# A change to a kernel

A Trainium2 kernel in raw Bass. Each change is traced through the code before it is run; then its result is given, and at the end why.

## The inputs

The reference program's inputs, by name, type and shape:

~~~text
x: float32 [32, 32, 256]
itok_B_1_198: int32 [32]
itok_Bx257_0_4111: int32 [32, 257]
itok_B_37_3939: int32 [32]
L0_cond_weights: float32 [200, 32, 32]
L1_cond_Wq: float32 [256, 256]
L1_cond_Wk: float32 [128, 256]
L1_cond_Wv: float32 [128, 256]
L1_cond_Wo: float32 [256, 256]
L1_cond_q_norm_scale: float32 [32]
L1_cond_k_norm_scale: float32 [32]
L1_cond_k_blocks: float32 [4112, 4, 16, 32]
L1_cond_v_blocks: float32 [4112, 4, 16, 32]
~~~

## The kernel

This version passes the check below. Parts that the changes do not touch are left out, as marked.

~~~python
from contextlib import ExitStack
import numpy as np
import concourse.bass as bass
from concourse import mybir
P = 128
B, C, T = 32, 32, 256
S = 200
H, G, HD = 8, 4, 32
H2 = H // G
BLOCK, WINDOW, NBLK = 16, 128, 257
NPHYS = 16 * NBLK
THETA, EPS = 10000.0, 1e-06
SCALE = 256.0 ** -0.5
QB = P // C
NQ = B // QB
ROWS = B * C
QUAD = 32
MS = WINDOW // BLOCK
EN = 3
NE = EN * B
KEYS = (MS + EN) * BLOCK
TAIL = EN * BLOCK
BH = P // MS
UNITS = B // 2
HALF = 4
KV = 2 * G * HD
BROW = BLOCK * KV
BIG = 8192.0
MASKED = 1e30
PI = float(np.float32(np.pi))
INV_2PI = float(np.float32(1 / (2 * np.pi)))
MAGIC = 1.5 * 2.0 ** 23
# ... lines 33 to 36 left out
ALU = mybir.AluOpType
ACT = mybir.ActivationFunctionType
X = mybir.AxisListType.X
def two_pi_parts():
    parts, rest = [], 2 * np.pi
    for _ in range(2):
        scale = 2.0 ** (11 - np.floor(np.log2(rest)))
        part = np.floor(rest * scale) / scale
        parts.append(float(part))
        rest -= part
    return parts + [float(np.float32(rest))]
CONST_COLS = {
# ... lines 49 to 69 left out
SPREAD_COLS = 3 * P
FIRST_CONSTS = 9
SECOND_CONSTS = 14
def const_slices():
    out, at = {}, 0
    for name, n in CONST_COLS.items():
        out[name] = slice(at, at + n)
        at += n
    return out, at
# ... lines 79 to 108 left out
def mask_constants():
    return np.zeros((1, 1), np.float32), np.zeros((1, 1), np.float32)
def build(nc, x, cond, kv_len, tables_len, cond_w, w_qkv, w_o, q_scale, k_scale, kv_rows,
# ... lines 112 to 114 left out
    tail_image = nc.dram_tensor("tail_image", (NE, BROW), F32, kind="Internal").ap()
    with ExitStack() as ctx:
        def sb(name, shape, dt=F32):
            return ctx.enter_context(nc.sbuf_tensor(name, shape, dt))
        def sem(name):
            return ctx.enter_context(nc.semaphore(name))
        cst = sb("cst", [P, width - SPREAD_COLS])
        at_cst = {name: slice(w.start - SPREAD_COLS, w.stop - SPREAD_COLS) for name, w in where.items()}
        def const(name, rows=slice(0, P)):
            return cst[rows, at_cst[name]]
        ident = const("ident")
# ... lines 126 to 141 left out
        KVt = sb("KVt", [P, BROW])
# ... lines 143 to 151 left out
        kvr_f = sb("kvr_f", [P, 2, B])
        from_b = sb("from_b", [P, B, EN], F16)
        key_b = sb("key_b", [P, B, EN], F16)
        entry_diag = sb("entry_diag", [NE, NE])
        entry_b = sb("entry_b", [P, NE])
# ... lines 157 to 159 left out
        idx_rep = sb("idx_rep", [P, 3], I32)
        row_pick = sb("row_pick", [NE, 2, NQ * EN])
        own_sel = sb("own_sel", [P, 2, NQ, EN])
        own = sb("own", [P, 2, NQ])
        lost = sb("lost", [P, NQ])
        dest_f = sb("dest_f", [P, NQ])
        idx_dest = sb("idx_dest", [P, NQ], I32)
        kvu = sb("kvu", [P, UNITS])
        lo = sb("lo", [P, UNITS])
        hi = sb("hi", [P, UNITS])
        first_key = sb("first_key", [P, UNITS])
        middle = sb("middle", [P, UNITS])
        reach = sb("reach", [P, UNITS])
        mask = sb("mask", [P, UNITS, KEYS], BF16)
        away = mask[:, :, :].bitcast(F16)
        posf = sb("posf", [P, NQ])
# ... lines 176 to 178 left out
        w1p = sb("w1p", [P, 2, HD])
        wneg = sb("wneg", [P, 2, HD // 2])
        cosw = sb("cosw", [P, 2, NQ, HD])
        sinw = sb("sinw", [P, 2, NQ, HD])
        x1 = sb("x1", [P, NQ, T])
        x1T = sb("x1T", [P, NQ, 2, P])
        ssk = sb("ssk", [P, NQ, G])
        ssq = sb("ssq", [P, NQ, H])
        rk1 = sb("rk1", [P, HALF, G, HD])
        rk2 = sb("rk2", [P, HALF, G, HD])
        newkv = sb("newkv", [P, NQ, KV])
        q_cos = x_sb
        q_sin = sb("q_sin", [P, NQ, H * HD])
        q_scale_rows = sb("q_scale_rows", [P, UNITS, G])
        V1 = sb("V1", [P, B, G * HD])
        V2 = sb("V2", [P, B, G * HD])
        KT = sb("KT", [P, B, KEYS])
        QT = sb("QT", [P, B, H2, C])
        Sm = sb("Sm", [P, 2, G, KEYS])
        nmax = sb("nmax", [P, UNITS, G])
        esum = sb("esum", [P, UNITS, G])
        rsum = sb("rsum", [P, UNITS, G])
        Pm = sb("Pm", [P, 3, G, KEYS])
        PT2 = sb("PT2", [P, 2, G, P])
        def reused(t, at, shape):
            flat = t.rearrange("p b h t -> p (b h t)") if len(t.shape) == 4 else t
            n = int(np.prod(shape))
            names = "abc"[:len(shape)]
            return flat[:, at:at + n].rearrange(f"p ({' '.join(names)}) -> p {' '.join(names)}",
                                                **dict(zip(names, shape)))
        PT1 = reused(newkv[:, :, :].rearrange("p j n -> p (j n)"), 0, (2, G, P))
        oT = reused(newkv[:, :, :].rearrange("p j n -> p (j n)"), 2 * G * P, (2, H2, P))
        spread_kv = KT[0:B, 6:9, :].rearrange("p b k -> p (b k)")[:, 0:SPREAD_COLS]
        wsel = KT[0:B, 0:6, :].rearrange("p b k -> p (b k)")[:, 0:C * C]
        turned = KT[0:B, 9:15, :].rearrange("p b k -> p (b k)")[:, 0:C * C].rearrange("c (b d) -> c b d", b=B)
        beats, later = (reused(QT[:, :, :, :], k * NQ * NE // 2, (NQ * NE // 2,)).bitcast(F16).rearrange(
            "p (j n) -> p j n", j=NQ) for k in range(2))
        sqk = reused(Sm[:, :, :, :], 0, (NQ, G, HD))
        sqq = reused(Pm[:, :, :, :], 0, (NQ, H, HD))
        bank = [ctx.enter_context(nc.psum_tensor(f"bank{i}", [P, 512], F32)) for i in range(8)]
        def two_tiles(i):
            return bank[i][:, :].rearrange("p (j n) -> p j n", j=2)
        ps_slots = bank[5][:, 0:3]
        ps_entry = bank[7][:, 0:NE]
        ps_rows = bank[6][:, 0:2 * NQ * EN]
        ps_S = bank[0:4]
        ps_PT1, ps_PT2 = bank[4], bank[5]
        ps_oT = bank[6][:, 0:2 * P]
        ps_y = bank[7][:, 0:T]
        l_kvcol, l_spread, l_kvrow, l_condcol, l_cst1, l_cst2, l_cst3, l_wq, l_wkv, l_wo, l_scale = (
# ... lines 229 to 244 left out
        values_here = [sem(f"values_here{q}") for q in range(NQ)]
# ... lines 246 to 253 left out
        mask_done = sem("mask_done")
        pad_zero = sem("pad_zero")
        diag_done = sem("diag_done")
        entry_ps = sem("entry_ps")
# ... lines 258 to 273 left out
        q_rms_done = sem("q_rms_done")
        q_read = sem("q_read")
        qrow_done = sem("qrow_done")
        x1_ps = sem("x1_ps")
        x1_done = sem("x1_done")
        qt_ps = sem("qt_ps")
        qt_done = sem("qt_done")
        kt_ps = sem("kt_ps")
        kt_act = sem("kt_act")
        kt_dve = sem("kt_dve")
        s_ps = [sem(f"s_ps{g}") for g in range(G)]
        masked_done = sem("masked_done")
        exp_done = sem("exp_done")
        rsum_done = sem("rsum_done")
        norm_done = sem("norm_done")
        pt1_ps = sem("pt1_ps")
        pt2_ps = sem("pt2_ps")
        pt1_done = sem("pt1_done")
        pt2_done = sem("pt2_done")
        ot_ps = sem("ot_ps")
        ot_done = sem("ot_done")
        y_ps = sem("y_ps")
        y_done = sem("y_done")
        y_stored = sem("y_stored")
        def every_partition(row, n):
            return row.rearrange("(a n) -> a n", a=1).to_broadcast([P, n])
        def half(g):
            return slice(HALF * g, HALF * (g + 1))
        wqkv_rows = w_qkv.rearrange("(k p) n -> p k n", p=P)
        table_cells = tables_len.rearrange("b (n a) -> (b n) a", a=1)
        cache_blocks = kv_rows.rearrange("(n o) f -> n (o f)", o=BLOCK)
        image_rows = tail_image.rearrange("n (o f) -> (n o) f", f=KV)
        KT_ACT = (0, 2, 4, 6)
        def copy_keys(copy, n):
            o = BLOCK // 4 * (n % 4)
            if 4 <= n < 8:
                return copy(KT[:, :, WINDOW:].rearrange("p b (e o) -> p b e o", o=BLOCK)[:, :, :, o:o + 4],
                            bank[min(n, 7)][:, 0:4 * NE].rearrange("p (o b e) -> p b e o", o=4, e=EN))
            batches = slice(BH * (n // 8), BH * (n // 8 + 1))
            return copy(KT[:, batches, 0:WINDOW].rearrange("p b (s o) -> p b s o", o=BLOCK)[:, :, :, o:o + 4],
                        bank[min(n, 7)][:, :].rearrange("p (o b s) -> p b s o", o=4, s=MS))
        block = ctx.enter_context(nc.Block())
        @block.sync
        def _(sp):
            x_rows = x.rearrange("(j p) f -> p j f", p=P)
            sp.dma_start(kv_col[:, :], kv_len.rearrange("(b a) -> b a", a=1)).then_inc(l_kvcol, 16)
            sp.dma_start(spread_kv, consts[0:B, where["spread_kv"]]).then_inc(l_spread, 16)
            for g in range(2):
                sp.dma_start(x_sb[:, half(g), :], x_rows[:, half(g), :]).then_inc(l_x[g], 16)
            sp.dma_start(wqkv_sb[:, :, H * HD:], wqkv_rows[:, :, H * HD:]).then_inc(l_wkv, 16)
            sp.dma_start(wqkv_sb[:, :, 0:H * HD], wqkv_rows[:, :, 0:H * HD]).then_inc(l_wq, 16)
            sp.wait_ge(tails_here, 16)
            sp.dma_start(tail_image, KVt[0:NE, :]).then_inc(tails_stored, 16)
            sp.dma_start(wo_sb[:, :, :], w_o.rearrange("(k p) n -> p k n", p=P)).then_inc(l_wo, 16)
            def cells(t):
                return t.rearrange("s (o f) -> s o f", f=KV)[:, :, G * HD:]
            def place_values(q):
                if q == 0:
                    sp.wait_ge(tails_again, 16)
                    sp.wait_ge(pad_zero, 2)
                if q % (NQ // 2) == 0:
                    sp.wait_ge(mains_here[q // (NQ // 2)], 16)
                    sp.wait_ge(mains_again[q // (NQ // 2)], 16)
                for b in range(QB * q, QB * (q + 1)):
                    at = MS * (b % BH)
                    sp.dma_start(V1[:, b, :], cells(KVm[at:at + MS, b // BH, :])).then_inc(values_here[q], 16)
                    sp.dma_start(V2[0:TAIL, b, :], cells(KVt[EN * b:EN * (b + 1), :])).then_inc(values_here[q], 16)
            for q in range(NQ):
                place_values(q)
            out_rows = out.rearrange("(j p) f -> p j f", p=P)
            for q in range(NQ):
                sp.wait_ge(y_done, q + 1)
                sp.dma_start(out_rows[:, q, :], x1[:, q, :]).then_inc(y_stored, 16)
            sp.wait_ge(y_stored, 16 * NQ)
        @block.gpsimd
        def _(pool):
            def pick(i):
                return bass.IndirectOffsetOnAxis(ap=i, axis=0)
            pool.wait_ge(l_condcol, 16)
            pool.indirect_dma_start(wsel[:, :], None, cond_w, pick(cond_col[:, 0:1]),
                                    bounds_check=S - 1, oob_is_err=False).then_inc(wsel_here, 16)
            pool.wait_ge(idx_table_done, 1)
            pool.indirect_dma_start(blk_i[0:NE, 2:3], None, table_cells, pick(idx_table[0:NE, 2:3]),
                                    bounds_check=B * (NBLK + 1) - 1, oob_is_err=False).then_inc(blk_tail_here, 16)
            for h in range(2):
                pool.indirect_dma_start(blk_i[:, h:h + 1], None, table_cells, pick(idx_table[:, h:h + 1]),
                                        bounds_check=B * (NBLK + 1) - 1, oob_is_err=False).then_inc(blk_main_here, 16)
            pool.wait_ge(blk_tail_here, 16)
            pool.indirect_dma_start(KVt[0:NE, :], None, cache_blocks, pick(blk_i[0:NE, 2:3]),
                                    bounds_check=NPHYS - 1, oob_is_err=False).then_inc(tails_here, 16)
            pool.wait_ge(blk_main_here, 32)
            pool.wait_ge(tails_here, 16)
            for h in range(2):
                pool.indirect_dma_start(KVm[:, h, :], None, cache_blocks, pick(blk_i[:, h:h + 1]),
                                        bounds_check=NPHYS - 1, oob_is_err=False).then_inc(mains_here[h], 16)
            pool.wait_ge(idx_dest_done, 1)
            pool.wait_ge(tails_stored, 16)
            for j in range(NQ):
                if j % HALF == 0:
                    pool.wait_ge(newk_done, j // HALF + 1)
                if j % 2 == 0:
                    pool.wait_ge(newv_done, j // 2 + 1)
                pool.indirect_dma_start(image_rows, pick(idx_dest[:, j:j + 1]), newkv[:, j, :], None,
                                        bounds_check=NE * BLOCK - 1, oob_is_err=False).then_inc(new_stored, 16)
            pool.wait_ge(new_stored, 16 * NQ)
            pool.wait_ge(idx_rep_done, 1)
            pool.indirect_dma_start(KVt[0:NE, :], None, tail_image, pick(idx_rep[0:NE, 2:3]),
                                    bounds_check=NE - 1, oob_is_err=False).then_inc(tails_again, 16)
            pool.wait_ge(mains_here[0], 16)
            pool.indirect_dma_start(KVm[:, 0, :], None, tail_image, pick(idx_rep[:, 0:1]),
                                    bounds_check=NE - 1, oob_is_err=False).then_inc(mains_again[0], 16)
            pool.wait_ge(mains_here[1], 16)
            pool.indirect_dma_start(KVm[:, 1, :], None, tail_image, pick(idx_rep[:, 1:2]),
                                    bounds_check=NE - 1, oob_is_err=False).then_inc(mains_again[1], 16)
            for u in range(UNITS):
                pool.wait_ge(rsum_done, u + 1)
                nc.gpsimd.tensor_tensor(
                    Pm[:, u % 3, :, :], Pm[:, u % 3, :, :],
                    rsum[:, u, :].rearrange("p (g a) -> p g a", a=1).to_broadcast([P, G, KEYS]),
                    ALU.mult).then_inc(norm_done, 1)
        @block.scalar
        def _(act):
            sizes = list(CONST_COLS.values())
            lead, first, second = (sum(sizes[:n]) for n in (1, FIRST_CONSTS, SECOND_CONSTS))
            act.dma_start(cond_col[:, :], cond.rearrange("(b a) -> b a", a=1)).then_inc(l_condcol, 16)
            act.dma_start(cst[:, 0:first - lead], consts[:, lead:first]).then_inc(l_cst1, 16)
            act.dma_start(kv_row[:, :], every_partition(kv_len, B)).then_inc(l_kvrow, 16)
            act.dma_start(cst[:, first - lead:second - lead], consts[:, first:second]).then_inc(l_cst2, 16)
            act.dma_start(cst[:, second - lead:], consts[:, second:]).then_inc(l_cst3, 16)
            act.dma_start(nscale[:, 0, :], every_partition(q_scale, HD)).then_inc(l_scale, 16)
            act.dma_start(nscale[:, 1, :], every_partition(k_scale, HD)).then_inc(l_scale, 16)
            act_steps = [0]
            def act_step(ins):
                act_steps[0] += 1
                ins.then_inc(act_own, 1)
            def act_sync():
                act.wait_ge(act_own, act_steps[0])
            nc.scalar.memzero(PT2[:, :, :, :].rearrange("p s g m -> p (s g m)")).then_inc(pad_zero, 1)
            nc.scalar.memzero(V2[:, :, :].rearrange("p b d -> p (b d)")).then_inc(pad_zero, 1)
            act.wait_ge(l_kvrow, 16)
            act.wait_ge(l_cst1, 16)
            plus, minus = (const("magic")[:, k:k + 1] for k in range(2))
            for c in range(QB):
                rows = slice(QUAD * c, QUAD * (c + 1))
                nc.scalar.activation(posf[rows, :], kv_row[rows, c:B:QB], ACT.Identity,
                                     bias=const("row_t", rows)).then_inc(pos_done, 1)
            act.wait_ge(pos_done, QB)
            for j in range(NQ):
                act_step(nc.scalar.activation(
                    ang[:, :, j, :],
                    const("inv_freq").rearrange("p (k f) -> p k f", k=1).to_broadcast([P, 2, HD // 2]),
                    ACT.Copy, scale=posf[:, j:j + 1]))
            act_sync()
            act_step(nc.scalar.activation(turns[:, 1, :, :], ang[:, 1, :, :], ACT.Identity, scale=INV_2PI,
                                          bias=const("quarter")))
# ... lines 429 to 432 left out
            nc.scalar.activation(turns[:, :, :, :], turns[:, :, :, :], ACT.Identity, bias=minus
                                 ).then_inc(turns_done, 1)
            act.wait_ge(trig_arg, 1)
            nc.scalar.activation(trig[:, :, :, :], ang[:, :, :, :], ACT.Sin).then_inc(trig_done, 1)
            act.wait_ge(x1T_ps, QB)
            for g in range(2):
                for i in range(QB):
                    nc.scalar.copy(x1T[:, half(g), :, QUAD * i:QUAD * (i + 1)].rearrange("p j k d -> p (j k) d"),
                                   bank[i][:, 256 * g:256 * (g + 1)].rearrange("p (n d) -> p n d", d=C)
                                   ).then_inc(x1T_done, 1)
            def split_kv(k):
                act.wait_ge(kv_ps, k + 1)
                nc.scalar.activation(sqk[:, 2 * k:2 * k + 2, :, :],
                                     two_tiles(4 + k)[:, :, 0:G * HD].rearrange("p j (h d) -> p j h d", d=HD),
                                     ACT.Square).then_inc(k_sq_done, 1)
                nc.scalar.copy(newkv[:, 2 * k:2 * k + 2, G * HD:], two_tiles(4 + k)[:, :, G * HD:]
                               ).then_inc(newv_done, 1)
            def root(rms, g, summed, done):
                act.wait_ge(summed, g + 1)
                nc.scalar.activation(rms[:, half(g), :], rms[:, half(g), :], ACT.Sqrt,
                                     bias=const("eps"), scale=1.0 / HD).then_inc(done, 1)
# ... lines 454 to 458 left out
            root(ssk, 1, k_ss_done, k_rms_done)
            act.wait_ge(limits_done, 2)
            act.wait_ge(l_cst3, 16)
            for u in range(UNITS):
                nc.scalar.activation(away[:, u, :], const("keys"), ACT.Abs, bias=middle[:, u:u + 1]
                                     ).then_inc(away_done, 1)
            for k in range(NQ // 2):
                act.wait_ge(qp_ps, k + 1)
                nc.scalar.activation(sqq[:, 2 * k:2 * k + 2, :, :],
                                     two_tiles(k).rearrange("p j (h d) -> p j h d", d=HD),
                                     ACT.Square).then_inc(q_sq_done, 1)
            for k in range(NQ // 2):
                act.wait_ge(x1_ps, k + 1)
                nc.scalar.copy(x1[:, 2 * k:2 * k + 2, :].rearrange("p j f -> p (j f)"), bank[4 + k][:, :]
                               ).then_inc(x1_done, 1)
            for k in range(NQ // 2):
                act.wait_ge(qt_ps, k + 1)
                nc.scalar.copy(QT[:, 8 * k:8 * (k + 1), :, :],
                               bank[4 + k][:, :].rearrange("p (h b t) -> p b h t", h=H2, b=8)).then_inc(qt_done, 1)
            act.wait_ge(q_ss_done, 2)
            for i in range(QB):
                for h in range(H2):
                    src = slice(QUAD * i, QUAD * (i + 1))
                    to = slice(64 * (i % 2) + QUAD * h, 64 * (i % 2) + QUAD * (h + 1))
                    nc.scalar.activation(q_scale_rows[to, i // 2:UNITS:2, :], ssq[src, :, G * h:G * (h + 1)],
                                         ACT.Sqrt, bias=const("eps", src), scale=1.0 / HD).then_inc(q_rms_done, 1)
            def place_keys(n):
                act.wait_ge(kt_ps, n + 1)
                copy_keys(nc.scalar.copy, n).then_inc(kt_act, 1)
            for n in KT_ACT:
                place_keys(n)
            def exps(u):
                for g in range(G):
                    act.wait_ge(masked_done, G * u + g + 1)
                    if u >= 3 and g == 0:
                        act.wait_ge(pt1_ps, u - 2)
                        act.wait_ge(pt2_ps, u - 2)
                    nc.scalar.activation(Pm[:, u % 3, g, :], Sm[:, u % 2, g, :], ACT.Exp, scale=-1.0,
                                         bias=nmax[:, u, g:g + 1], accum_out=esum[:, u, g:g + 1]
                                         ).then_inc(exp_done, 1)
            def copy_pt1(u):
                act.wait_ge(pt1_ps, u + 1)
                if u >= 2:
                    act.wait_ge(ot_ps, u - 1)
                nc.scalar.copy(PT1[:, u % 2, :, :].rearrange("p g m -> p (g m)"), ps_PT1[:, :]).then_inc(pt1_done, 1)
            for n in range(UNITS + 2):
                if n < UNITS:
                    exps(n)
                if n < 4:
                    place_keys(8 + n)
                if n >= 2:
                    copy_pt1(n - 2)
        @block.vector
        def _(dve):
            steps = [0]
            def step(ins):
                steps[0] += 1
                ins.then_inc(dve_own, 1)
            def sync():
                dve.wait_ge(dve_own, steps[0])
            def link(ins):
                step(ins)
                sync()
# ... lines 522 to 531 left out
            link(nc.vector.transpose(turned.rearrange("c b d -> c d b"),
                                     wsel.rearrange("b (c d) -> b d c", c=C)))
            for i in range(QB):
                nc.vector.tensor_tensor(
                    wcd[QUAD * i:QUAD * (i + 1), :, :], turned[:, i:B:QB, :],
                    const("eye32", slice(0, C)).rearrange("p (a d) -> p a d", a=1).to_broadcast([C, NQ, C]), ALU.add
                ).then_inc(wcd_done, 1)
            dve.wait_ge(l_kvrow, 16)
# ... lines 540 to 543 left out
            def per_entry(t):
                return t.rearrange("p (b a) -> p b a", a=1).to_broadcast([P, B, EN])
# ... lines 546 to 549 left out
            for par in range(2):
# ... lines 551 to 553 left out
                step(nc.vector.tensor_scalar(first_key[rows, :], kvr_f[rows, 1, par:B:2], -float(BLOCK),
                                             float(WINDOW), ALU.mult, ALU.add))
            dve.wait_ge(pos_done, QB)
            step(nc.vector.tensor_copy(pos_i[:, :], posf[:, :]))
            link(nc.vector.tensor_scalar(kvj_i[:, :], posf[:, :], const("row_t"), None, ALU.subtract))
# ... lines 559 to 573 left out
            def per_tile_entry(t):
                return t.rearrange("p (j a) -> p j a", a=1).to_broadcast([P, NQ, NE])
            def entries(t):
                return t.rearrange("p (a n) -> p a n", a=1).to_broadcast([P, NQ, NE])
# ... lines 578 to 595 left out
            nc.vector.tensor_scalar(entry_diag[:, :], const("ident", slice(0, NE))[:, 0:NE], blk_f[0:NE, 2:3], None,
                                    ALU.mult).then_inc(diag_done, 1)
# ... lines 598 to 639 left out
            def per_tile(w):
                return w.rearrange("p (a f) -> p a f", a=1).to_broadcast([P, NQ, nh])
            def rotation_tables(part):
                for at in (0, nh):
                    step(nc.vector.tensor_tensor(cosw[:, part, :, at:at + nh], trig[:, 1, :, :],
                                                 per_tile(w1p[:, part, at:at + nh]), ALU.mult))
                step(nc.vector.tensor_tensor(sinw[:, part, :, 0:nh], trig[:, 0, :, :],
                                             per_tile(wneg[:, part, :]), ALU.mult))
                link(nc.vector.tensor_tensor(sinw[:, part, :, nh:], trig[:, 0, :, :],
                                             per_tile(w1p[:, part, 0:nh]), ALU.mult))
            def table(t, part, tile, at, n, heads):
                return t[:, part, tile:tile + 2, at:at + n].rearrange("p j (a d) -> p j a d", a=1).to_broadcast(
                    [P, 2, heads, n])
            def rotate_keys(g):
                for k in range(2):
                    dve.wait_ge(newv_done, 2 * g + k + 1)
                    src = two_tiles(4 + 2 * g + k)[:, :, 0:G * HD].rearrange("p j (h d) -> p j h d", d=HD)
                    tile, at = 2 * (2 * g + k), slice(2 * k, 2 * k + 2)
                    step(nc.vector.tensor_tensor(rk1[:, at, :, :], src, table(cosw, 1, tile, 0, HD, G),
                                                 ALU.mult))
                    step(nc.vector.tensor_tensor(rk2[:, at, :, 0:nh], src[:, :, :, nh:],
                                                 table(sinw, 1, tile, 0, nh, G), ALU.mult))
                    step(nc.vector.tensor_tensor(rk2[:, at, :, nh:], src[:, :, :, 0:nh],
                                                 table(sinw, 1, tile, nh, nh, G), ALU.mult))
                sync()
            def scaled(rows, r1, rms, g, heads):
                return nc.vector.tensor_tensor(
                    rows.rearrange("p j (h d) -> p j h d", d=HD), r1[:, :, :, :],
                    rms[:, half(g), :].rearrange("p j (h a) -> p j h a", a=1).to_broadcast([P, HALF, heads, HD]),
                    ALU.mult)
# ... lines 670 to 679 left out
            def heads(t, k):
                return t[:, 2 * k:2 * k + 2, :].rearrange("p j (h d) -> p j h d", d=HD)
# ... lines 682 to 690 left out
            for g in range(2):
                nc.vector.tensor_reduce(ssq[:, half(g), :], sqq[:, half(g), :, :], X, ALU.add).then_inc(q_ss_done, 1)
            for u in range(UNITS):
                dve.wait_ge(away_done, u + 1)
                nc.vector.tensor_scalar(mask[:, u, :], away[:, u, :], reach[:, u:u + 1], MASKED,
                                        ALU.is_gt, ALU.mult).then_inc(mask_done, 1)
            dve.wait_ge(q_rms_done, 2 * QB)
            link(nc.vector.reciprocal(q_scale_rows[:, :, :], q_scale_rows[:, :, :]))
            for n in range(8):
                if n not in KT_ACT:
                    dve.wait_ge(kt_ps, n + 1)
                    copy_keys(nc.vector.tensor_copy, n).then_inc(kt_dve, 1)
            def masked(u):
                if u == 0:
                    dve.wait_ge(mask_done, UNITS)
                if u >= 2:
                    dve.wait_ge(exp_done, G * (u - 1))
                for g in range(G):
                    dve.wait_ge(s_ps[g], u + 1)
                    nc.vector.tensor_tensor_reduce(
                        Sm[:, u % 2, g, :], ps_S[g][:, 0:KEYS], mask[:, u, :], q_scale_rows[:, u, g:g + 1], 3e38,
                        ALU.add, ALU.min,
                        nmax[:, u, g:g + 1]).then_inc(masked_done, 1)
            def invert(u):
                dve.wait_ge(exp_done, G * (u + 1))
                nc.vector.reciprocal(rsum[:, u, :], esum[:, u, :]).then_inc(rsum_done, 1)
            def copy_pt2(u):
                dve.wait_ge(pt2_ps, u + 1)
                if u == 0:
                    dve.wait_ge(pad_zero, 1)
                if u >= 2:
                    dve.wait_ge(ot_ps, u - 1)
                nc.vector.tensor_copy(PT2[0:TAIL, u % 2, :, :].rearrange("p g m -> p (g m)"), ps_PT2[0:TAIL, :]
                                      ).then_inc(pt2_done, 1)
            def copy_ot(q):
                dve.wait_ge(ot_ps, 2 * (q + 1))
                if q >= 2:
                    dve.wait_ge(y_ps, q - 1)
                nc.vector.tensor_copy(oT[:, q % 2, :, :].rearrange("p h (i t) -> p i h t", i=QB),
                                      ps_oT.rearrange("p (i h t) -> p i h t", i=QB, h=H2)).then_inc(ot_done, 1)
            def finish_y(q):
                dve.wait_ge(y_ps, q + 1)
                if q == 0:
                    dve.wait_ge(x1_done, NQ // 2)
                nc.vector.tensor_tensor(x1[:, q, :], ps_y, x1[:, q, :], ALU.add).then_inc(y_done, 1)
            for n in range(UNITS + 4):
                if n < UNITS:
                    masked(n)
                if 1 <= n < UNITS + 1:
                    invert(n - 1)
                if 2 <= n < UNITS + 2:
                    copy_pt2(n - 2)
                if n >= 4 and n % 2 == 0:
                    copy_ot((n - 4) // 2)
                if n >= 5 and n % 2 == 1:
                    finish_y((n - 5) // 2)
        @block.tensor
        def _(pe):
            def x1_columns(j):
                for k in range(2):
                    for i in range(QB):
                        rows = slice(QUAD * i, QUAD * (i + 1))
                        last = nc.tensor.matmul(bank[i][:, C * (2 * j + k):C * (2 * j + k + 1)],
                                                x_sb[rows, j, P * k:P * (k + 1)], wcd[rows, j, :],
                                                start=True, stop=True, skip_group_check=True)
                        if j == NQ - 1 and k == 1:
                            last.then_inc(x1T_ps, 1)
            def project(k, to, columns, done):
                for j in range(2):
                    for f in range(2):
                        last = nc.tensor.matmul(to[:, j, :], x1T[:, 2 * k + j, f, :], wqkv_sb[:, f, columns],
                                                start=(f == 0), stop=(f == 1))
                last.then_inc(done, 1)
            pe.wait_ge(l_spread, 16)
            pe.wait_ge(slots_done, 1)
            for k in range(3):
                last = nc.tensor.matmul(ps_slots[:, k:k + 1], spread_kv[:, P * k:P * (k + 1)], slot_f[:, :],
                                        start=(k == 0), stop=(k == 2), skip_group_check=True)
            last.then_inc(slots_ps, 1)
            for g in range(2):
                pe.wait_ge(l_x[g], 16)
            pe.wait_ge(wcd_done, QB)
            for j in range(NQ):
                x1_columns(j)
            pe.wait_ge(l_cst3, 16)
            pe.wait_ge(diag_done, 1)
            nc.tensor.matmul(ps_entry, const("ones", slice(0, NE)), entry_diag[:, :], start=True, stop=True
                             ).then_inc(entry_ps, 1)
            pe.wait_ge(rows_pick_done, 1)
            nc.tensor.matmul(ps_rows, const("same_i", slice(0, NE)), row_pick[:, :, :].rearrange("p w n -> p (w n)"),
                             start=True, stop=True).then_inc(rows_ps, 1)
            pe.wait_ge(l_wkv, 16)
            for k in range(NQ // 2):
                pe.wait_ge(x1T_done, QB * (k // 2 + 1))
                if k == 2:
                    pe.wait_ge(rows_taken, 1)
# ... lines 787 to 790 left out
            for k in range(NQ // 2):
                pe.wait_ge(newv_done, k + 1)
                pe.wait_ge(newk_done, k // 2 + 1)
                for j in range(2):
                    for f in range(2):
                        last = nc.tensor.transpose(two_tiles(4 + k)[:, j, P * f:P * (f + 1)],
                                                   x1T[:, 2 * k + j, f, :], ident)
                last.then_inc(x1_ps, 1)
            def q_columns(k):
                pe.wait_ge(qrow_done, 3 * (k + 1))
                pe.wait_ge(x1_done, k + 1)
                for h in range(H2):
                    for j in range(2):
                        for part in (q_cos, q_sin):
                            last = nc.tensor.matmul(bank[4 + k][:, 256 * h + P * j:256 * h + P * (j + 1)],
                                                    part[:, 2 * k + j, P * h:P * (h + 1)], ident,
                                                    start=(part is q_cos), stop=(part is q_sin))
                last.then_inc(qt_ps, 1)
            for k in range(NQ // 2):
                q_columns(k)
            def k_columns(n):
                o = 4 * (n % 4)
                for k in range(4):
                    keys = slice((o + k) * KV, (o + k) * KV + G * HD)
                    if 4 <= n < 8:
                        last = nc.tensor.transpose(bank[min(n, 7)][:, NE * k:NE * (k + 1)], KVt[0:NE, keys],
                                                   ident[0:NE, 0:NE])
                    else:
                        last = nc.tensor.transpose(bank[min(n, 7)][:, P * k:P * (k + 1)], KVm[:, n // 8, keys], ident)
                last.then_inc(kt_ps, 1)
            pe.wait_ge(mains_here[0], 16)
            for n in range(8):
# ... lines 823 to 829 left out
            def scores(u):
                if u == 0:
                    pe.wait_ge(kt_act, len(KT_ACT))
                    pe.wait_ge(kt_dve, 8 - len(KT_ACT))
                if u == UNITS // 2:
                    pe.wait_ge(kt_act, len(KT_ACT) + 4)
                for par in range(2):
                    b = 2 * u + par
                    for g in range(G):
                        if u >= 1 and par == 0:
                            pe.wait_ge(masked_done, G * (u - 1) + g + 1)
                        rows = slice(QUAD * g, QUAD * (g + 1))
                        last = nc.tensor.matmul(ps_S[g][64 * par:64 * (par + 1), 0:KEYS],
                                                QT[rows, b, :, :].rearrange("p h t -> p (h t)"), KT[rows, b, :],
                                                start=True, stop=True, skip_group_check=True)
                        if par == 1:
                            last.then_inc(s_ps[g], 1)
            def p_columns(u):
                pe.wait_ge(norm_done, u + 1)
                if u >= 1:
                    pe.wait_ge(pt1_done, u)
                for g in range(G):
                    last = nc.tensor.transpose(ps_PT1[:, P * g:P * (g + 1)], Pm[:, u % 3, g, 0:WINDOW], ident)
                last.then_inc(pt1_ps, 1)
                if u >= 1:
                    pe.wait_ge(pt2_done, u)
                for g in range(G):
                    last = nc.tensor.transpose(ps_PT2[0:TAIL, P * g:P * (g + 1)], Pm[:, u % 3, g, WINDOW:], ident)
                last.then_inc(pt2_ps, 1)
            def values(u):
                if u % 2 == 0:
                    pe.wait_ge(values_here[u // 2], 16 * 2 * QB)
                if u % 2 == 0 and u >= 2:
                    pe.wait_ge(ot_done, u // 2)
                pe.wait_ge(pt1_done, u + 1)
                pe.wait_ge(pt2_done, u + 1)
                for vals, cols in ((V1, PT1), (V2, PT2)):
                    for par in range(2):
                        for g in range(G):
                            at = P * (u % 2) + 64 * par
                            last = nc.tensor.matmul(
                                ps_oT[QUAD * g:QUAD * (g + 1), at:at + 64], vals[:, 2 * u + par, HD * g:HD * (g + 1)],
                                cols[:, u % 2, g, 64 * par:64 * (par + 1)],
                                start=(vals is V1 and u % 2 == 0 and par == 0), stop=True, skip_group_check=True)
                last.then_inc(ot_ps, 1)
            def output(q):
                if q == 0:
                    pe.wait_ge(l_wo, 16)
                if q == 0:
                    pe.wait_ge(kt_act, len(KT_ACT) + 4)
                else:
                    pe.wait_ge(y_done, q)
                pe.wait_ge(ot_done, q + 1)
                for h in range(H2):
                    last = nc.tensor.matmul(ps_y, oT[:, q % 2, h, :], wo_sb[:, h, :], start=(h == 0), stop=(h == 1))
                last.then_inc(y_ps, 1)
            for n in range(UNITS + 4):
                if n < UNITS:
                    scores(n)
                if n < 4:
                    if n == 0:
                        pe.wait_ge(mains_here[1], 16)
                        pe.wait_ge(mains_again[1], 16)
                    else:
                        pe.wait_ge(kt_act, len(KT_ACT) + n)
                    k_columns(8 + n)
                if 3 <= n < UNITS + 3:
                    values(n - 3)
                if 2 <= n < UNITS + 2:
                    p_columns(n - 2)
                if n >= 5 and n % 2 == 1:
                    output((n - 5) // 2)
def kernel(x, itok_B_1_198, itok_Bx257_0_4111, itok_B_37_3939, L0_cond_weights, L1_cond_Wq, L1_cond_Wk,
           L1_cond_Wv, L1_cond_Wo, L1_cond_q_norm_scale, L1_cond_k_norm_scale, L1_cond_k_blocks,
           L1_cond_v_blocks):
    import concourse.bacc as bacc
    import ml_dtypes
    from concourse.bass_utils import run_bass_kernel_spmd as run
    def q_order(w):
        return np.asarray(w).reshape(G, H2, HD, -1).transpose(1, 0, 2, 3).reshape(H * HD, -1)
    wo_T = np.asarray(L1_cond_Wo).T
    mask_left, mask_band = mask_constants()
    arrays = {
        "x": np.asarray(x).reshape(ROWS, T),
        "cond": np.asarray(itok_B_1_198),
        "kv_len": np.asarray(itok_B_37_3939),
        "tables_len": np.concatenate([np.asarray(itok_Bx257_0_4111), np.asarray(itok_B_37_3939)[:, None]], axis=1),
        "cond_w": np.asarray(L0_cond_weights).reshape(S, C * C),
        "w_qkv": np.concatenate([q_order(L1_cond_Wq).T, np.asarray(L1_cond_Wk).T, np.asarray(L1_cond_Wv).T], axis=1),
        "w_o": q_order(wo_T),
        "q_scale": np.asarray(L1_cond_q_norm_scale),
        "k_scale": np.asarray(L1_cond_k_norm_scale),
        "kv_rows": np.concatenate([np.asarray(a).transpose(0, 2, 1, 3).reshape(NPHYS * BLOCK, G * HD)
                                   for a in (L1_cond_k_blocks, L1_cond_v_blocks)], axis=1),
        "consts": constants(),
        "mask_left": mask_left.astype(ml_dtypes.bfloat16),
        "mask_band": mask_band.astype(ml_dtypes.bfloat16),
    }
    nc = bacc.Bacc("TRN2", target_bir_lowering=False, num_devices=1)
    arrays = {k: np.ascontiguousarray(a) for k, a in arrays.items()}
    aps = [nc.dram_tensor(k, a.shape, mybir.dt.from_np(a.dtype), kind="ExternalInput").ap()
           for k, a in arrays.items()]
    out = nc.dram_tensor("out", (ROWS, T), F32, kind="ExternalOutput").ap()
    new_rows = nc.dram_tensor("new_rows", (ROWS, 2 * G * HD), F32, kind="Internal").ap()
    dyn_mask = nc.dram_tensor("dyn_mask", (B, KEYS), BF16, kind="Internal").ap()
    build(nc, *aps, out, new_rows, dyn_mask)
    r = run(nc, [arrays], core_ids=[0])
    return r.results[0]["out"].reshape(B, C, T)
~~~

## The check

Each version is built for the chip and then run in the instruction-level simulator with its race detector on. The run must end, and the outputs must be finite and agree with the reference within bounds. A version can fail by a data race, a semaphore race, a deadlock, NaN or inf, wrong values, a read of memory that it has not written, or a refusal by the build. The simulator fills memory that was never written with NaN and refuses most reads of bytes that still belong to an earlier tile. The race detector takes semaphore waits and drains, with what follows from them, as order. Queue order serves between TensorE's matmuls and transposes, except in the row-tile case below; on another engine it does not order a compute instruction's write after an earlier compute instruction's read, whatever the distance. It also counts as data races, when nothing orders them, two engines on one PSUM bank and 32-partition quadrant, reads included; two matmuls from different row tiles of one tiling mode into one bank and quadrant; and two Pool instructions in which different Q7 cores both read or both write the same 16 partitions, the cores being counted from each operand's start partition. A wait on an engine's compute instruction covers its earlier compute instructions. Most reads of SBUF or PSUM bytes last written under another tensor's name are refused, padding included.

## Change 1, to the kernel above

~~~diff
--- before.py
+++ after.py
@@ -191,7 +191,7 @@
         q_sin = sb("q_sin", [P, NQ, H * HD])
         q_scale_rows = sb("q_scale_rows", [P, UNITS, G])
         V1 = sb("V1", [P, B, G * HD])
-        V2 = sb("V2", [P, B, G * HD])
+        V2 = sb("V2", [P, NQ, 2, G * HD])
         KT = sb("KT", [P, B, KEYS])
         QT = sb("QT", [P, B, H2, C])
         Sm = sb("Sm", [P, 2, G, KEYS])
@@ -199,6 +199,7 @@
         esum = sb("esum", [P, UNITS, G])
         rsum = sb("rsum", [P, UNITS, G])
         Pm = sb("Pm", [P, 3, G, KEYS])
+        Pt = sb("Pt", [P, 2, G, 2, 64])
         PT2 = sb("PT2", [P, 2, G, P])
         def reused(t, at, shape):
             flat = t.rearrange("p b h t -> p (b h t)") if len(t.shape) == 4 else t
@@ -286,11 +287,13 @@
         exp_done = sem("exp_done")
         rsum_done = sem("rsum_done")
         norm_done = sem("norm_done")
+        tail_norm_done = sem("tail_norm_done")
         pt1_ps = sem("pt1_ps")
         pt2_ps = sem("pt2_ps")
         pt1_done = sem("pt1_done")
         pt2_done = sem("pt2_done")
         ot_ps = sem("ot_ps")
+        quad_ps = sem("quad_ps")
         ot_done = sem("ot_done")
         y_ps = sem("y_ps")
         y_done = sem("y_done")
@@ -337,7 +340,8 @@
                 for b in range(QB * q, QB * (q + 1)):
                     at = MS * (b % BH)
                     sp.dma_start(V1[:, b, :], cells(KVm[at:at + MS, b // BH, :])).then_inc(values_here[q], 16)
-                    sp.dma_start(V2[0:TAIL, b, :], cells(KVt[EN * b:EN * (b + 1), :])).then_inc(values_here[q], 16)
+                    odd = 64 * (b // 2 % 2)
+                    sp.dma_start(V2[odd:odd + TAIL, b // QB, b % 2, :], cells(KVt[EN * b:EN * (b + 1), :])).then_inc(values_here[q], 16)
             for q in range(NQ):
                 place_values(q)
             out_rows = out.rearrange("(j p) f -> p j f", p=P)
@@ -387,10 +391,15 @@
                                     bounds_check=NE - 1, oob_is_err=False).then_inc(mains_again[1], 16)
             for u in range(UNITS):
                 pool.wait_ge(rsum_done, u + 1)
-                nc.gpsimd.tensor_tensor(
-                    Pm[:, u % 3, :, :], Pm[:, u % 3, :, :],
-                    rsum[:, u, :].rearrange("p (g a) -> p g a", a=1).to_broadcast([P, G, KEYS]),
-                    ALU.mult).then_inc(norm_done, 1)
+                inverse = rsum[:, u, :].rearrange("p (g a) -> p g a", a=1)
+                nc.gpsimd.tensor_tensor(Pm[:, u % 3, :, 0:WINDOW], Pm[:, u % 3, :, 0:WINDOW],
+                                        inverse.to_broadcast([P, G, WINDOW]), ALU.mult).then_inc(norm_done, 1)
+                if u == 0:
+                    pool.wait_ge(pad_zero, 2)
+                if u >= 4 and u % 2 == 0:
+                    pool.wait_ge(pt2_ps, u // 2 - 1)
+                nc.gpsimd.tensor_tensor(Pt[:, u // 2 % 2, :, u % 2, 0:TAIL], Pm[:, u % 3, :, WINDOW:],
+                                        inverse.to_broadcast([P, G, TAIL]), ALU.mult).then_inc(tail_norm_done, 1)
         @block.scalar
         def _(act):
             sizes = list(CONST_COLS.values())
@@ -408,8 +417,8 @@
                 ins.then_inc(act_own, 1)
             def act_sync():
                 act.wait_ge(act_own, act_steps[0])
-            nc.scalar.memzero(PT2[:, :, :, :].rearrange("p s g m -> p (s g m)")).then_inc(pad_zero, 1)
-            nc.scalar.memzero(V2[:, :, :].rearrange("p b d -> p (b d)")).then_inc(pad_zero, 1)
+            nc.scalar.memzero(V2[:, :, :, :].rearrange("p q r d -> p (q r d)")).then_inc(pad_zero, 1)
+            nc.scalar.memzero(Pt[:, :, :, :, :].rearrange("p s g u k -> p (s g u k)")).then_inc(pad_zero, 1)
             act.wait_ge(l_kvrow, 16)
             act.wait_ge(l_cst1, 16)
             plus, minus = (const("magic")[:, k:k + 1] for k in range(2))
@@ -492,7 +501,7 @@
                     act.wait_ge(masked_done, G * u + g + 1)
                     if u >= 3 and g == 0:
                         act.wait_ge(pt1_ps, u - 2)
-                        act.wait_ge(pt2_ps, u - 2)
+                        act.wait_ge(tail_norm_done, u - 2)
                     nc.scalar.activation(Pm[:, u % 3, g, :], Sm[:, u % 2, g, :], ACT.Exp, scale=-1.0,
                                          bias=nmax[:, u, g:g + 1], accum_out=esum[:, u, g:g + 1]
                                          ).then_inc(exp_done, 1)
@@ -714,16 +723,14 @@
             def invert(u):
                 dve.wait_ge(exp_done, G * (u + 1))
                 nc.vector.reciprocal(rsum[:, u, :], esum[:, u, :]).then_inc(rsum_done, 1)
-            def copy_pt2(u):
-                dve.wait_ge(pt2_ps, u + 1)
-                if u == 0:
-                    dve.wait_ge(pad_zero, 1)
-                if u >= 2:
-                    dve.wait_ge(ot_ps, u - 1)
-                nc.vector.tensor_copy(PT2[0:TAIL, u % 2, :, :].rearrange("p g m -> p (g m)"), ps_PT2[0:TAIL, :]
+            def copy_pt2(q):
+                dve.wait_ge(pt2_ps, q + 1)
+                if q >= 2:
+                    dve.wait_ge(quad_ps, q - 1)
+                nc.vector.tensor_copy(PT2[:, q % 2, :, :].rearrange("p g m -> p (g m)"), ps_PT2[:, :]
                                       ).then_inc(pt2_done, 1)
             def copy_ot(q):
-                dve.wait_ge(ot_ps, 2 * (q + 1))
+                dve.wait_ge(quad_ps, q + 1)
                 if q >= 2:
                     dve.wait_ge(y_ps, q - 1)
                 nc.vector.tensor_copy(oT[:, q % 2, :, :].rearrange("p h (i t) -> p i h t", i=QB),
@@ -738,8 +745,8 @@
                     masked(n)
                 if 1 <= n < UNITS + 1:
                     invert(n - 1)
-                if 2 <= n < UNITS + 2:
-                    copy_pt2(n - 2)
+                if n >= 3 and n % 2 == 1 and n < UNITS + 3:
+                    copy_pt2((n - 3) // 2)
                 if n >= 4 and n % 2 == 0:
                     copy_ot((n - 4) // 2)
                 if n >= 5 and n % 2 == 1:
@@ -851,10 +858,12 @@
                 for g in range(G):
                     last = nc.tensor.transpose(ps_PT1[:, P * g:P * (g + 1)], Pm[:, u % 3, g, 0:WINDOW], ident)
                 last.then_inc(pt1_ps, 1)
-                if u >= 1:
-                    pe.wait_ge(pt2_done, u)
+            def p_tail_columns(q):
+                pe.wait_ge(tail_norm_done, 2 * (q + 1))
+                if q >= 1:
+                    pe.wait_ge(pt2_done, q)
                 for g in range(G):
-                    last = nc.tensor.transpose(ps_PT2[0:TAIL, P * g:P * (g + 1)], Pm[:, u % 3, g, WINDOW:], ident)
+                    last = nc.tensor.transpose(ps_PT2[:, P * g:P * (g + 1)], Pt[:, q % 2, g, :, :].rearrange("p u k -> p (u k)"), ident)
                 last.then_inc(pt2_ps, 1)
             def values(u):
                 if u % 2 == 0:
@@ -862,16 +871,25 @@
                 if u % 2 == 0 and u >= 2:
                     pe.wait_ge(ot_done, u // 2)
                 pe.wait_ge(pt1_done, u + 1)
-                pe.wait_ge(pt2_done, u + 1)
-                for vals, cols in ((V1, PT1), (V2, PT2)):
-                    for par in range(2):
-                        for g in range(G):
-                            at = P * (u % 2) + 64 * par
+                for par in range(2):
+                    for g in range(G):
+                        at = P * (u % 2) + 64 * par
+                        last = nc.tensor.matmul(
+                            ps_oT[QUAD * g:QUAD * (g + 1), at:at + 64], V1[:, 2 * u + par, HD * g:HD * (g + 1)],
+                            PT1[:, u % 2, g, 64 * par:64 * (par + 1)],
+                            start=(u % 2 == 0 and par == 0), stop=True, skip_group_check=True)
+                last.then_inc(ot_ps, 1)
+            def tail_part(q):
+                pe.wait_ge(pt2_done, q + 1)
+                for par in range(2):
+                    for g in range(G):
+                        for odd in range(2):
+                            rows, at = slice(64 * odd, 64 * (odd + 1)), P * odd + 64 * par
                             last = nc.tensor.matmul(
-                                ps_oT[QUAD * g:QUAD * (g + 1), at:at + 64], vals[:, 2 * u + par, HD * g:HD * (g + 1)],
-                                cols[:, u % 2, g, 64 * par:64 * (par + 1)],
-                                start=(vals is V1 and u % 2 == 0 and par == 0), stop=True, skip_group_check=True)
-                last.then_inc(ot_ps, 1)
+                                ps_oT[QUAD * g:QUAD * (g + 1), at:at + 64], V2[rows, q, par, HD * g:HD * (g + 1)],
+                                PT2[rows, q % 2, g, 64 * par:64 * (par + 1)],
+                                start=False, stop=True, skip_group_check=True)
+                last.then_inc(quad_ps, 1)
             def output(q):
                 if q == 0:
                     pe.wait_ge(l_wo, 16)
@@ -895,8 +913,12 @@
                     k_columns(8 + n)
                 if 3 <= n < UNITS + 3:
                     values(n - 3)
+                    if n % 2 == 0:
+                        tail_part((n - 4) // 2)
                 if 2 <= n < UNITS + 2:
                     p_columns(n - 2)
+                    if n % 2 == 1:
+                        p_tail_columns((n - 3) // 2)
                 if n >= 5 and n % 2 == 1:
                     output((n - 5) // 2)
 def kernel(x, itok_B_1_198, itok_Bx257_0_4111, itok_B_37_3939, L0_cond_weights, L1_cond_Wq, L1_cond_Wk,
~~~

### Trace

1. Hunks in order.
- `V2` changes from [P, B, 128] to [P, NQ, 2, 128].
- `Pt` [P, 2, G, 2, 64] is new.
- Semaphores `tail_norm_done` and `quad_ps` are new.
- Sync queue: V2 destination rows become 0..47 or 64..111, by the parity of unit `b // 2`.
- Pool: the product is split. Keys 0..127 stay in Pm (`norm_done`); the 48 tail keys go to Pt (`tail_norm_done`).
- Scalar: memzeros are now of V2 and Pt; `exps` swaps its `pt2_ps` wait for `tail_norm_done`.
- Vector: `copy_pt2` runs per pair of units over 128 partitions; `copy_ot` waits on `quad_ps`.
- Tensor: `p_tail_columns(q)` into bank 5; `values` does V1 only; `tail_part(q)` adds V2 products into bank 6; loop placement.

2. Space and shapes. V2 falls from 32*128*4 = 16384 to 8*2*128*4 = 8192 bytes per partition, and Pt adds 2*4*2*64*4 = 4096, so the total shrinks. `Pt[:, q % 2, g, :, :].rearrange("p u k -> p (u k)")` is 128 contiguous columns, so its transpose is 128 by 128 fp32, 128 columns of bank 5; four of them fill the 2 KiB bank exactly.

3. V2 filling. For b=0..3 (q=0), units are 0,0,1,1, so rows start at 0,0,64,64 and the index is `[0, b % 2]`. For b=31 the place is rows 64..111, q=7, par 1. Are rows 48..63 and 112..127 read unwritten? `memzero(V2...)` covers all 128, and `place_values(0)` has `sp.wait_ge(pad_zero, 2)` before its first copy. The bytes are written under the name V2.

4. Pt filling. Columns 48..63 of each half come from the second memzero. Pool has `pool.wait_ge(pad_zero, 2)` at u=0 before its first Pt write. Transpose reads of the whole 128 columns follow `tail_norm_done` at 2(q+1), hence Pool's completed work, which itself followed the memzero. PT2 is then written over all 128 partitions by `copy_pt2`, so dropping its memzero leaves no unwritten rows.

5. Is Pt overwritten early? At u=4, slot 0 is needed again; `pool.wait_ge(pt2_ps, 1)` covers transpose group 0. At u=5 the same wait, earlier on the queue, serves. At u=6 slot 1 waits for 2, and at u=14 slot 1 waits for 6, which is group 5, the previous user of slot 1. These match.

6. Is Pm overwritten early by `exps`? At u=3, slot 0 last held unit 0: `pt1_ps >= 1` covers the transpose of its keys and `tail_norm_done >= 1` covers Pool's reading of its tail. At u=15 both waits ask for 13, which is unit 12. Pool's two products of one unit touch disjoint bytes of Pm, both start at partition 0, and core k keeps its own 16 partitions in both; no core crosses into another's share.

7. Semaphore counts and cycles. Iteration n=3: PE runs `scores(3)`, `values(0)`, `p_columns(1)`, `p_tail_columns(0)`. The last needs `tail_norm_done >= 2`, from units 0 and 1; their reciprocals are issued by DVE at n=1 and n=2. DVE at n=3 then runs `copy_pt2(0)`. At n=4, PE runs `values(1)` and `tail_part(0)`, which needs `pt2_done >= 1`, and DVE runs `copy_ot(0)` on `quad_ps >= 1`. At n=5, `values(2)` needs `ot_done >= 1`, and `p_tail_columns(1)` needs `tail_norm_done >= 4`, from `invert(3)` at DVE n=4. Last trips: `p_tail_columns(7)` and `copy_pt2(7)` at n=17, `values(15)`, `tail_part(7)` and `copy_ot(7)` at n=18, `output(7)` and `finish_y(7)` at n=19. No cycle appears.

8. Banks between engines. Bank 5: `p_tail_columns(q)` waits for `pt2_done >= q`, so PE writes only after DVE's previous read. Bank 6: `copy_ot(q)` starts at `quad_ps >= q+1`, and the next PE write, `values(2q+2)`, has `pe.wait_ge(ot_done, u // 2)` = q+1. PT2 slot reuse at q=2 waits for `quad_ps >= 1`. PT1 is guarded by `ot_ps`, now raised after the V1 matmuls, its only readers. All of these are ordered.

9. Accumulation. In a pair, the V1 matmul with u even and par 0 has start True, clearing the bits of bank 6 in quadrant g. The other V1 columns (64..127, 128..255) find clear bits and overwrite. `tail_part` then adds with start False on columns whose bits are set. For odd=1, columns 128..255 belong to the odd unit, and rows 64..127 of V2 and PT2 hold that unit's tails. The arithmetic is right.

10. Row tiles in `tail_part`. Operands are `V2[rows, ...]` and `PT2[rows, ...]` with `rows = slice(64 * odd, 64 * (odd + 1))`. That is K=64: odd=0 takes row tile 0..63 of the array and odd=1 takes row tile 64..127. Outputs for a fixed g are `ps_oT[QUAD * g:QUAD * (g + 1), at:at + 64]`, same quadrant g, all in bank 6. Trip par=0, g=0: odd=0 writes partitions 0..31, columns 0..63; odd=1 writes partitions 0..31, columns 128..191. M is 32 in both, so the tiling mode is the same. Does anything sit between them?

11. The two are consecutive in the innermost loop, with no wait between; the only increment is `quad_ps` on the very last matmul. Does queue order serve? The Trainium skill's PSUM page states that different row tiles may not access one PSUM bank at the same time, that software must keep them apart, and that doing so into one bank × quadrant raised an error or gave silently wrong sums on trn2. The TensorE page adds that matmuls on differing row groups run concurrently, starting about 4 ns apart. The check's exception to TensorE queue order is exactly this case.

12. Do disjoint columns rescue it? 0..63 against 128..191 differ, but the conflict goes by bank × quadrant, and 256 fp32 columns lie in the one 2 KiB bank. Elsewhere the kernel's row-tiled matmuls land apart: `x1_columns` uses `bank[i]` per row tile i, and `scores` uses `ps_S[g]` per row tile g. Here both row tiles share bank 6. The conflict recurs for each par, g and q.

13. Other matmuls. V1 products use all 128 rows, so they differ in tiling mode from the tail ones and the named rule does not apply between them. `p_tail_columns` and `output` also use all rows.

14. Weighing. Buffers, counts, accumulation and initialisation close. The fault left is the row-tile pair in `tail_part`, met first at `tail_part(0)` with par=0, g=0, and present on every schedule because no wait intervenes. The forecast is a data race reported as a PSUM bank conflict; the values would otherwise be expected to agree.

Verdict before the run: it fails with a data race (chance of passing: 4 in 100).

### Result

The version failed with a data race.

~~~text
PsumBankConflict: PSUM bank conflict (core 0): PE WRITE(bank6) and the earlier PE WRITE(bank6) both use PSUM bank 6, partitions 0-31, and nothing orders them: the earlier instruction is PE instruction #266 and engine PE is only synchronized with PE instructions through #249. PSUM collision: two Tensor Engine matmuls from different row tiles (stationary operands at SBUF partitions 0 and 64, tiling mode 64x32) write the same PSUM bank quadrant (partitions 0-31 and 0-31) without ordering. The PE array runs different row tiles of one tiling mode concurrently; on trn2 this is NRT error 1004 (PSUM_COLLISION) at 4 or more fp32 columns per matmul and silently wrong sums at 1-2 columns.
Prior Instruction I-1395 :  PE Matmult wait:S[pt2_done]>=1 out=[dt.float32@bank6_set:[[512, 32], [1, 64]]] in=[dt.float32@PT2_set:[[1024, 64], [1, 64]], dt.float32@V2_set:[[2048, 64], [1, 32]]] start_tensor_calc=False stop_tensor_calc=True tile_size=(64, 32) tile_position=(0, 0) 
Current Instruction I-1396 :  PE Matmult out=[dt.float32@bank6_set+128:[[512, 32], [1, 64]]] in=[dt.float32@PT2_set+65536:[[1024, 64], [1, 64]], dt.float32@V2_set+131072:[[2048, 64], [1, 32]]] start_tensor_calc=False stop_tensor_calc=True tile_size=(64, 32) tile_position=(64, 0) 
~~~

## Trying a fix

Step 10 of the trace found this fault. The message's I-1395 and I-1396 are its trip `par=0`, `g=0` of `tail_part(0)`: tile positions (0, 0) and (64, 0), outputs at bank 6 columns 0 and 128, partitions 0-31. A repair must supply a wait between the row tiles.

~~~diff
--- before.py
+++ after.py
@@ -295,4 +295,5 @@
         ot_ps = sem("ot_ps")
         quad_ps = sem("quad_ps")
+        tail_even_ps = sem("tail_even_ps")
         ot_done = sem("ot_done")
         y_ps = sem("y_ps")
@@ -882,7 +883,9 @@
             def tail_part(q):
                 pe.wait_ge(pt2_done, q + 1)
-                for par in range(2):
-                    for g in range(G):
-                        for odd in range(2):
+                for odd in range(2):
+                    if odd == 1:
+                        pe.wait_ge(tail_even_ps, q + 1)
+                    for par in range(2):
+                        for g in range(G):
                             rows, at = slice(64 * odd, 64 * (odd + 1)), P * odd + 64 * par
                             last = nc.tensor.matmul(
@@ -890,5 +893,5 @@
                                 PT2[rows, q % 2, g, 64 * par:64 * (par + 1)],
                                 start=False, stop=True, skip_group_check=True)
-                last.then_inc(quad_ps, 1)
+                    last.then_inc(tail_even_ps if odd == 0 else quad_ps, 1)
             def output(q):
                 if q == 0:
~~~

All eight products of row tile 0 now finish before the first of row tile 64, since the wait for `q + 1` counts the last of them. Between pairs, `values(2q+2)` waits on `ot_done`, which follows `quad_ps`, so the return to row tile 0 is ordered too. `quad_ps` still rises once a pair. The sums keep their columns. The risk is one more semaphore and a fault hidden behind the first; traced counts and buffers close, so both look small. Chance of passing: 92 in 100.

The patched version passed the check.

The pass confirms that a wait between the row tiles removes the conflict, and that no second fault in the check lay behind it; the patched version was not run on a chip. The patch cures the fault and keeps the whole change. It gives up the overlap of the two row tiles: the products at row 64 wait for all eight at row 0, those in other quadrants included. A wait is not the only possible repair, as the try puts it: row tiles that write different banks or different quadrants would not conflict either.

## Why change 1 failed

The deciding rule stands in the Trainium skill's page on PSUM and in the message: matmuls from different row tiles of one tiling mode must not write one bank and quadrant unordered, disjoint columns or not. Before the change, `vals[:, 2 * u + par, ...]` and `cols[:, u % 2, g, ...]` took all 128 rows, so there was a single row tile and queue order was enough.

The fault is real on trn2: that page gives error 1004 from 4 fp32 columns per matmul, and these have 64. This kernel on a chip is not run.

The trace in hindsight. The forecast before the first run was right. Steps 10 to 12 decided it: they named the two row tiles, the shared quadrant and bank, the missing wait and the column ranges. The patched version keeps the new `V2` layout, `Pt`, the split Pool products, the pair-wise `copy_pt2` and both new semaphores. It also keeps the accumulation of step 9, with the tail products in another order. The closing remark of step 14, that the values would otherwise agree, is not run for the failing version; with the wait added they agree within the bounds. The verdict rested on no left-out line.

To carry over. When a change splits a matmul's contraction rows into row tiles, check that matmuls from different row tiles of one tiling mode never write the same PSUM bank and 32-partition quadrant without a wait or an explicit drain that orders them, even at disjoint columns.
